# Second layer's attention matrix formed in transposed orientation, with the key-softmax normalisation moved ahead of the product

A Trainium2 kernel in raw Bass, reviewed for correctness before it was run.

## The reference

~~~python
import numpy as np
import jax
import jax.numpy as jnp
def _softmax(x, axis=-1):
    return jax.nn.softmax(x, axis=axis)
def _gelu(x):
    return jax.nn.gelu(x, approximate=True)
def _silu(x):
    return jax.nn.silu(x)
def _sigmoid(x):
    return jax.nn.sigmoid(x)
def _layernorm(x, axis=-1, eps=1e-05):
    m = jnp.mean(x, axis=axis, keepdims=True)
    v = jnp.var(x, axis=axis, keepdims=True)
    return (x - m) / jnp.sqrt(v + eps)
def _scatter_add(tgt, idx, src, axis=0):
    return tgt.at[idx].add(src)
def _segment_sum(src, seg, n):
    return jax.ops.segment_sum(src, seg, n)
kernel_name = 'mk_cond_seq_d2_seqx_r4_29a394'
def setup_inputs(seed: int=0):
    np.random.seed(seed)
    _w = jnp.asarray
    def _rec_inputs():
        import jax
        import jax.numpy as jnp
        _rk = jax.random.key(seed)
        x = 7.22e-05 + 1 * jax.random.normal(jax.random.fold_in(_rk, 1), (16, 256, 256), jnp.float32)
        _lenS = 256 - jax.random.randint(jax.random.fold_in(_rk, 7), (16,), 0, max(1, 256 // 4) + 1, jnp.int32)
        _lenS2 = 256 - jax.random.randint(jax.random.fold_in(_rk, 8), (16,), 0, max(1, 256 // 4) + 1, jnp.int32)
        cond_2048 = 0.00782532 + 1.00527 * jax.random.normal(jax.random.fold_in(_rk, 11), (16, 512), jnp.float32)
        _validS = jnp.arange(256)[None, :] < _lenS[:, None]
        _validS2 = jnp.arange(256)[None, :] < _lenS2[:, None]
        _causal = jnp.tril(jnp.ones((256, 256), dtype=bool))
        mask_BxSx1_fk1 = jnp.where(jnp.ones((16, 256, 1), dtype=bool), 1.0, 0.0).astype(jnp.float32)
        mask_BxS_ik0 = jnp.where(jnp.broadcast_to(_validS[:, :], (16, 256)), 0, 1).astype(jnp.int32)
        return (x, cond_2048, mask_BxSx1_fk1, mask_BxS_ik0)
    x, cond_2048, mask_BxSx1_fk1, mask_BxS_ik0 = _rec_inputs()
    def _L0_cond_setup():
        import jax, jax.numpy as jnp
        import numpy as np
        B, T, D, H, TE = (4, 512, 256, 8, 512)
        EPS = 1e-05
        def _ln(x, w, b):
            m = jnp.mean(x, axis=-1, keepdims=True)
            v = jnp.mean((x - m) ** 2, axis=-1, keepdims=True)
            return (x - m) * jax.lax.rsqrt(v + EPS) * w + b
        key = jax.random.key(seed)
        ks = jax.random.split(key, 16)
        s = 0.02
        inp = {'x': jax.random.normal(ks[0], (B, T, D), jnp.float32), 'emb': jax.random.normal(ks[1], (B, TE), jnp.float32), 'src_mask': (jax.random.uniform(ks[2], (B, T, 1)) > 0.2).astype(jnp.float32), 'num_head': H, 'ln_w': jnp.ones((D,), jnp.float32), 'ln_b': jnp.zeros((D,), jnp.float32), 'Wq': jax.random.normal(ks[3], (D, D), jnp.float32) * s, 'bq': jnp.zeros((D,), jnp.float32), 'Wk': jax.random.normal(ks[4], (D, D), jnp.float32) * s, 'bk': jnp.zeros((D,), jnp.float32), 'Wv': jax.random.normal(ks[5], (D, D), jnp.float32) * s, 'bv': jnp.zeros((D,), jnp.float32), 'W_emb': jax.random.normal(ks[6], (TE, 2 * D), jnp.float32) * s, 'b_emb': jnp.zeros((2 * D,), jnp.float32), 'ln2_w': jnp.ones((D,), jnp.float32), 'ln2_b': jnp.zeros((D,), jnp.float32), 'W_out': jax.random.normal(ks[7], (D, D), jnp.float32) * s, 'b_out': jnp.zeros((D,), jnp.float32)}
        return inp
    _L0_cond_all = _L0_cond_setup()
    _L0_cond_in = {k: v for k, v in _L0_cond_all.items() if k in ('ln_w', 'ln_b', 'Wq', 'bq', 'Wk', 'bk', 'Wv', 'bv', 'W_emb', 'b_emb', 'ln2_w', 'ln2_b', 'W_out', 'b_out')}
    del _L0_cond_all
    def _L1_cond_setup():
        import jax, jax.numpy as jnp
        import numpy as np
        H = 16
        LN_EPS = 1e-05
        def _layernorm(x, scale, bias):
            mu = jnp.mean(x, axis=-1, keepdims=True)
            var = jnp.var(x, axis=-1, keepdims=True)
            return (x - mu) * jax.lax.rsqrt(var + LN_EPS) * scale + bias
        key = jax.random.key(seed)
        ks = jax.random.split(key, 8)
        B, T, D, E = (4, 1024, 256, 512)
        s = 0.02
        return {'x': jax.random.normal(ks[0], (B, T, D), jnp.float32), 'emb': jax.random.normal(ks[1], (B, E), jnp.float32), 'src_mask': jax.random.randint(ks[2], (B, T), 0, 2).astype(jnp.int32), 'norm_scale': jnp.ones((D,), jnp.float32), 'norm_bias': jnp.zeros((D,), jnp.float32), 'Wq': jax.random.normal(ks[3], (D, D), jnp.float32) * s, 'bq': jnp.zeros((D,), jnp.float32), 'Wk': jax.random.normal(ks[4], (D, D), jnp.float32) * s, 'bk': jnp.zeros((D,), jnp.float32), 'Wv': jax.random.normal(ks[5], (D, D), jnp.float32) * s, 'bv': jnp.zeros((D,), jnp.float32), 'film_emb_W': jax.random.normal(ks[6], (E, 2 * D), jnp.float32) * s, 'film_emb_b': jnp.zeros((2 * D,), jnp.float32), 'film_norm_scale': jnp.ones((D,), jnp.float32), 'film_norm_bias': jnp.zeros((D,), jnp.float32), 'film_out_W': jax.random.normal(ks[7], (D, D), jnp.float32) * s, 'film_out_b': jnp.zeros((D,), jnp.float32)}
    _L1_cond_all = _L1_cond_setup()
    _L1_cond_in = {k: v for k, v in _L1_cond_all.items() if k in ('norm_scale', 'norm_bias', 'Wq', 'bq', 'Wk', 'bk', 'Wv', 'bv', 'film_emb_W', 'film_emb_b', 'film_norm_scale', 'film_norm_bias', 'film_out_W', 'film_out_b')}
    del _L1_cond_all
    return {'x': x, 'cond_2048': cond_2048, 'mask_BxSx1_fk1': mask_BxSx1_fk1, 'mask_BxS_ik0': mask_BxS_ik0, 'L0_cond_ln_w': _L0_cond_in['ln_w'], 'L0_cond_ln_b': _L0_cond_in['ln_b'], 'L0_cond_Wq': _L0_cond_in['Wq'], 'L0_cond_bq': _L0_cond_in['bq'], 'L0_cond_Wk': _L0_cond_in['Wk'], 'L0_cond_bk': _L0_cond_in['bk'], 'L0_cond_Wv': _L0_cond_in['Wv'], 'L0_cond_bv': _L0_cond_in['bv'], 'L0_cond_W_emb': _L0_cond_in['W_emb'], 'L0_cond_b_emb': _L0_cond_in['b_emb'], 'L0_cond_ln2_w': _L0_cond_in['ln2_w'], 'L0_cond_ln2_b': _L0_cond_in['ln2_b'], 'L0_cond_W_out': _L0_cond_in['W_out'], 'L0_cond_b_out': _L0_cond_in['b_out'], 'L1_cond_norm_scale': _L1_cond_in['norm_scale'], 'L1_cond_norm_bias': _L1_cond_in['norm_bias'], 'L1_cond_Wq': _L1_cond_in['Wq'], 'L1_cond_bq': _L1_cond_in['bq'], 'L1_cond_Wk': _L1_cond_in['Wk'], 'L1_cond_bk': _L1_cond_in['bk'], 'L1_cond_Wv': _L1_cond_in['Wv'], 'L1_cond_bv': _L1_cond_in['bv'], 'L1_cond_film_emb_W': _L1_cond_in['film_emb_W'], 'L1_cond_film_emb_b': _L1_cond_in['film_emb_b'], 'L1_cond_film_norm_scale': _L1_cond_in['film_norm_scale'], 'L1_cond_film_norm_bias': _L1_cond_in['film_norm_bias'], 'L1_cond_film_out_W': _L1_cond_in['film_out_W'], 'L1_cond_film_out_b': _L1_cond_in['film_out_b']}
def reference(x, cond_2048, mask_BxSx1_fk1, mask_BxS_ik0, L0_cond_ln_w, L0_cond_ln_b, L0_cond_Wq, L0_cond_bq, L0_cond_Wk, L0_cond_bk, L0_cond_Wv, L0_cond_bv, L0_cond_W_emb, L0_cond_b_emb, L0_cond_ln2_w, L0_cond_ln2_b, L0_cond_W_out, L0_cond_b_out, L1_cond_norm_scale, L1_cond_norm_bias, L1_cond_Wq, L1_cond_bq, L1_cond_Wk, L1_cond_bk, L1_cond_Wv, L1_cond_bv, L1_cond_film_emb_W, L1_cond_film_emb_b, L1_cond_film_norm_scale, L1_cond_film_norm_bias, L1_cond_film_out_W, L1_cond_film_out_b):
    import jax
    import jax.numpy as jnp
    def _L0_cond_ref(x, emb, src_mask, num_head, ln_w, ln_b, Wq, bq, Wk, bk, Wv, bv, W_emb, b_emb, ln2_w, ln2_b, W_out, b_out):
        import jax, jax.numpy as jnp
        import numpy as np
        B, T, D, H, TE = (4, 512, 256, 8, 512)
        EPS = 1e-05
        def _ln(x, w, b):
            m = jnp.mean(x, axis=-1, keepdims=True)
            v = jnp.mean((x - m) ** 2, axis=-1, keepdims=True)
            return (x - m) * jax.lax.rsqrt(v + EPS) * w + b
        b, t, d = x.shape
        h = num_head
        dh = d // h
        xn = _ln(x, ln_w, ln_b)
        q = xn @ Wq + bq
        k = xn @ Wk + bk + (1.0 - src_mask) * -1000000.0
        q = jax.nn.softmax(q.reshape(b, t, h, dh), axis=-1)
        k = jax.nn.softmax(k.reshape(b, t, h, dh), axis=1)
        v = ((xn @ Wv + bv) * src_mask).reshape(b, t, h, dh)
        att = jnp.einsum('bnhd,bnhl->bhdl', k, v)
        y = jnp.einsum('bnhd,bhdl->bnhl', q, att).reshape(b, t, d)
        emb_out = (jax.nn.silu(emb) @ W_emb + b_emb)[:, None, :]
        scale, shift = jnp.split(emb_out, 2, axis=2)
        hh = _ln(y, ln2_w, ln2_b) * (1.0 + scale) + shift
        hh = jax.nn.silu(hh) @ W_out + b_out
        return x + hh
    def _L1_cond_ref(x, emb, src_mask, norm_scale, norm_bias, Wq, bq, Wk, bk, Wv, bv, film_emb_W, film_emb_b, film_norm_scale, film_norm_bias, film_out_W, film_out_b):
        import jax, jax.numpy as jnp
        import numpy as np
        H = 16
        LN_EPS = 1e-05
        def _layernorm(x, scale, bias):
            mu = jnp.mean(x, axis=-1, keepdims=True)
            var = jnp.var(x, axis=-1, keepdims=True)
            return (x - mu) * jax.lax.rsqrt(var + LN_EPS) * scale + bias
        B, T, D = x.shape
        dh = D // H
        xn = _layernorm(x, norm_scale, norm_bias)
        q = xn @ Wq + bq
        k = xn @ Wk + bk
        v = xn @ Wv + bv
        mask = (src_mask == 1)[:, :, None]
        k = jnp.where(mask, -jnp.inf, k)
        v = jnp.where(mask, 0.0, v)
        q = q.reshape(B, T, H, dh).transpose(0, 2, 1, 3)
        k = k.reshape(B, T, H, dh).transpose(0, 2, 1, 3)
        v = v.reshape(B, T, H, dh).transpose(0, 2, 1, 3)
        q = jax.nn.softmax(q, axis=-1)
        k = jax.nn.softmax(k, axis=2)
        attn = jnp.einsum('bhse,bhsd->bhed', k, v)
        y = jnp.einsum('bhtd,bhed->bhte', q, attn)
        y = y.transpose(0, 2, 1, 3).reshape(B, T, D)
        emb_out = jax.nn.silu(emb) @ film_emb_W + film_emb_b
        scale, shift = jnp.split(emb_out, 2, axis=-1)
        h = _layernorm(y, film_norm_scale, film_norm_bias) * (1.0 + scale[:, None, :]) + shift[:, None, :]
        h = jax.nn.silu(h) @ film_out_W + film_out_b
        return x + h
    x = _L0_cond_ref(x, cond_2048, mask_BxSx1_fk1, 8, L0_cond_ln_w, L0_cond_ln_b, L0_cond_Wq, L0_cond_bq, L0_cond_Wk, L0_cond_bk, L0_cond_Wv, L0_cond_bv, L0_cond_W_emb, L0_cond_b_emb, L0_cond_ln2_w, L0_cond_ln2_b, L0_cond_W_out, L0_cond_b_out)
    x = _L1_cond_ref(x, cond_2048, mask_BxS_ik0, L1_cond_norm_scale, L1_cond_norm_bias, L1_cond_Wq, L1_cond_bq, L1_cond_Wk, L1_cond_bk, L1_cond_Wv, L1_cond_bv, L1_cond_film_emb_W, L1_cond_film_emb_b, L1_cond_film_norm_scale, L1_cond_film_norm_bias, L1_cond_film_out_W, L1_cond_film_out_b)
    return x
_drawn_inputs = setup_inputs
def setup_inputs(seed=0):
    import zlib
    import numpy as np
    out = dict(_drawn_inputs(seed))
    spreads = {'L0_cond_ln_w': (1.0, 0.6),
     'L0_cond_ln_b': (0.0, 0.1),
     'L0_cond_bq': (0.0, 0.8),
     'L0_cond_bk': (0.0, 2.0),
     'L0_cond_bv': (0.0, 0.1),
     'L0_cond_b_emb': (0.0, 0.1),
     'L0_cond_ln2_w': (1.0, 0.2),
     'L0_cond_ln2_b': (0.0, 0.463),
     'L0_cond_b_out': (0.0, 0.1),
     'L1_cond_norm_scale': (1.0, 0.6),
     'L1_cond_norm_bias': (0.0, 0.3),
     'L1_cond_bq': (0.0, 0.607),
     'L1_cond_bk': (0.0, 2.0),
     'L1_cond_bv': (0.0, 0.1),
     'L1_cond_film_emb_b': (0.0, 0.273),
     'L1_cond_film_norm_scale': (1.0, 0.2),
     'L1_cond_film_norm_bias': (0.0, 0.358),
     'L1_cond_film_out_b': (0.0, 0.1)}
    factors = {'L0_cond_Wq': 8.0, 'L0_cond_Wk': 8.0, 'L1_cond_Wk': 4.21}
    for name, (base, spread) in spreads.items():
        noise = np.random.default_rng([zlib.crc32(name.encode()), seed]).standard_normal(out[name].shape)
        drawn = base * np.exp(spread * noise) if base else spread * noise
        out[name] = jnp.asarray(drawn.astype(out[name].dtype))
    for name, factor in factors.items():
        out[name] = (out[name] * factor).astype(out[name].dtype)
    return out
~~~

## The kernel before

This version passed the check below.

Parts that the change does not touch are left out, as marked.

~~~python
from contextlib import ExitStack
import concourse.bass as bass
from concourse import mybir
P = 128
ACT = mybir.ActivationFunctionType
ALU = mybir.AluOpType
F32 = mybir.dt.float32
F16 = mybir.dt.float16
I32 = mybir.dt.int32
AX_X = mybir.AxisListType.X
EPS = 1e-5
Z_SCALE = 256.0
W_SCALE = 64.0
G_SCALE = 64.0
QKV_SCALE = Z_SCALE * W_SCALE
OUT_SCALE = G_SCALE * W_SCALE * 2.0
MASK0 = 1.0e6
MASK1 = 1.0e30
BIG = 3.0e38
class Step:
    def __init__(self, base, front, layer=None):
        self.base, self.front, self.layer = base, front, layer
        self.static = layer is None
class Item:
    def __init__(self, step, back, sequences, layers):
        k = step.front - back
        self.index = step.base + k
        self.parity = k % 2
        self.static = step.static
        self.exists = not step.static or 0 <= k < sequences * layers
        self.layer = k // sequences if step.static else step.layer
        self.sequence = self.index - self.layer * sequences
        self.first_two = step.static and k < 2
        self.starts_layer = step.static and k % sequences == 0
        self.after_layer1 = self.layer == 1 and not self.starts_layer
        self.next_exists = not step.static or k < sequences * layers - 1
def two_layers(nc, x, cond_t, mask0_row, mask1_row, mask0_col, mask1_col, identity, indicators,
               columns, rows, w_in, w_emb, w_out, out):
    B, S, D = x.shape
    L = w_in.shape[0]
    TE = w_emb.shape[1]
    T, C, EC = S // P, D // P, TE // P
    DH = (32, 16)
    HEADS = [D // d for d in DH]
    HC = [P // d for d in DH]
    N = T * D
    LAST = B * L
# ... lines 48 to 50 left out
    mask_dram = nc.dram_tensor("mask_rows", (L, B, S), F32, kind="Internal").ap()
    ctx = ExitStack()
    with ctx:
        def sb(name, shape, dt=F32):
            return ctx.enter_context(nc.sbuf_tensor(name, shape, dt))
        def pair(name, shape, dt=F32):
            return [sb(f"{name}{i}", shape, dt) for i in range(2)]
        def bank(name):
            return ctx.enter_context(nc.psum_tensor(name, [P, 512], F32))
        def sem(name):
            return ctx.enter_context(nc.semaphore(name))
# ... lines 62 to 92 left out
        act_first = sb("act_first", [P, T])
        x_stats, x_mv, x_rstd = pair("x_stats", [P, T * 6]), pair("x_mv", [P, T * 2]), pair("x_rstd", [P, T])
        x_ve, y_ve, x_nm, x_shift = (pair(n, [P, T]) for n in ("x_ve", "y_ve", "x_nm", "x_shift"))
        z, z_hi, z_lo = pair("z", [P, N]), pair("z_hi", [P, N], F16), pair("z_lo", [P, N], F16)
        m_row, k_add = pair("m_row", [P, S]), pair("k_add", [P, C * S])
        k_neg, k_neg_max, k_sum = pair("k_neg", [P, C * S]), pair("k_neg_max", [P, C]), pair("k_sum", [P, C])
        ek, ek_row = pair("ek", [P, C * S]), pair("ek_row", [P, N])
        q_max, q_sub, eq = pair("q_max", [P, T * 16]), pair("q_sub", [P, N]), pair("eq", [P, N])
        eq_t, v = pair("eq_t", [P, C * S]), pair("v", [P, N])
        vcol = pair("vcol", [P, T])
        k_rsum, att_s = pair("k_rsum", [P, C]), pair("att_s", [P, C * P])
        att_e = [pair(f"att_e{l}_", [P, C * (P + HC[l])]) for l in range(L)]
        x_plus = pair("x_plus", [P, N])
        y_rsum, y_n = pair("y_rsum", [P, T * 16]), pair("y_n", [P, N])
        y_stats, y_mv, y_rstd = pair("y_stats", [P, T * 6]), pair("y_mv", [P, T * 2]), pair("y_rstd", [P, T])
        y_nm, y_shift, y_z = pair("y_nm", [P, T]), pair("y_shift", [P, T]), pair("y_z", [P, N])
        icol = pair("icol", [P, 2 * C])
        h, th, g = pair("h", [P, N]), pair("th", [P, N]), pair("g", [P, N])
        g_hi, g_lo = pair("g_hi", [P, N], F16), pair("g_lo", [P, N], F16)
        ps_zk = bank("ps_zk")
        ps_qv = [bank(f"ps_qv{t}") for t in range(T)]
        ps_eo = bank("ps_eo")
        ps_qy = bank("ps_qy")
        ps_att = bank("ps_att")
        ps_y = [bank(f"ps_y{t}") for t in range(T)]
        const_in, cond_in, col_in, mask_in = map(sem, ("const_in", "cond_in", "col_in", "mask_in"))
        w_in_s = [sem(f"w_in{l}") for l in range(L)]
        rows_in = [sem(f"rows_in{l}") for l in range(L)]
# ... lines 121 to 123 left out
        mask_rows_made, mask_rows_out = sem("mask_rows_made"), sem("mask_rows_out")
        ln_b_ready, lnw_ready, w_hi_made, w_ready = map(sem, ("ln_b_ready", "lnw_ready", "w_hi_made", "w_ready"))
        wo_hi_made, wo_ready = map(sem, ("wo_hi_made", "wo_ready"))
        rows_done, rows_made, rows_hi_made = map(sem, ("rows_done", "rows_made", "rows_hi_made"))
        rows_ready, ck_done, ck_made, ck_ready = map(sem, ("rows_ready", "ck_done", "ck_made", "ck_ready"))
        film_done, film_made, film_mixed, item_col_ready = map(
            sem, ("film_done", "film_made", "film_mixed", "item_col_ready"))
        cond_tanh, cond_silu, vmask_made = map(sem, ("cond_tanh", "cond_silu", "vmask_made"))
        neg_half_made, sel_cleared, sel_made, ind_made, block_mask_made = map(
            sem, ("neg_half_made", "sel_cleared", "sel_made", "ind_made", "block_mask_made"))
        x_bn, x_stats_ready, x_powered, x_shift_ready, z_ready = map(
            sem, ("x_bn", "x_stats_ready", "x_powered", "x_shift_ready", "z_ready"))
        zt_done, z_hi_ready, z_lo_ready = map(sem, ("zt_done", "z_hi_ready", "z_lo_ready"))
        k_done, k_add_ready, k_neg_ready, ek_ready = map(sem, ("k_done", "k_add_ready", "k_neg_ready", "ek_ready"))
        qv_done = [sem(f"qv{t}_done") for t in range(T)]
        q_max_ready, q_sub_ready, v_ready, eq_ready = map(sem, ("q_max_ready", "q_sub_ready", "v_ready", "eq_ready"))
        eqt_done, ekr_done, ek_row_ready, eq_t_ready = map(sem, ("eqt_done", "ekr_done", "ek_row_ready", "eq_t_ready"))
        k_rsum_ready, att_done, att_s_ready, att_t_done, att_t_ready = map(
            sem, ("k_rsum_ready", "att_done", "att_s_ready", "att_t_done", "att_t_ready"))
        y_done, y_rsum_ready, y_n_ready, y_bn, y_stats_ready = map(
            sem, ("y_done", "y_rsum_ready", "y_n_ready", "y_bn", "y_stats_ready"))
        y_powered, y_shift_ready, y_z_ready, yzt_done = map(
            sem, ("y_powered", "y_shift_ready", "y_z_ready", "yzt_done"))
        vcol_ready, icol_ready, h_ready, th_ready, g_ready, g_hi_ready, g_lo_ready = map(
            sem, ("vcol_ready", "icol_ready", "h_ready", "th_ready", "g_ready", "g_hi_ready", "g_lo_ready"))
        x_plus_ready, o_done, x_new, out_out = map(sem, ("x_plus_ready", "o_done", "x_new", "out_out"))
        block = ctx.enter_context(nc.Block())
        def wait_apart(engine, item, *waits):
            if not item.static:
                for _, value in waits:
                    engine.compute_val(value)
# ... lines 155 to 170 left out
        def at(step, back):
            return Item(step, back, B, L)
        def part(tile, i, width=D):
            return tile[:, i * width:(i + 1) * width]
        @block.sync
        def _(sp):
            def load(tile, source, sem):
                sp.dma_start(tile, source).then_inc(sem, 16)
            def load_chunked(tile, source, chunks, sem):
                load(tile[:, :].rearrange("p (c n) -> p c n", c=chunks), source.rearrange("(c p) n -> p c n", p=P), sem)
            def load_sequences(first, n, sem):
# ... lines 182 to 223 left out
        def _(act):
            act.dma_start(x_all[:, 0:N].rearrange("p (t f) -> p t f", t=T), x_dram[:, 0]).then_inc(x_in[0], 16)
            act.dma_start(ident[:, :], identity).then_inc(const_in, 16)
            act.dma_start(head_ind[:, :], indicators).then_inc(const_in, 16)
            act.dma_start(x_all[:, N:2 * N].rearrange("p (t f) -> p t f", t=T), x_dram[:, 1]).then_inc(x_in[1], 16)
# ... lines 229 to 233 left out
            def cond_half_tanh():
                act.wait_ge(cond_in, 48)
                nc.scalar.activation(cond_t2[:, :], cond[:, :], ACT.Tanh, scale=0.5).then_inc(cond_tanh, 1)
            def weights_high(l):
                W = 3 * D
                act.wait_ge(lnw_ready, l + 1)
                act.wait_ge(w_in_s[l], 16)
                for c in range(C):
                    nc.scalar.activation(part(w_hi[l], c, W), part(w_raw[l], c, W), ACT.Copy,
                                         scale=lnw[l][:, c:c + 1]).then_inc(w_hi_made, 1)
            def row_biases_high(l):
                act.wait_ge(rows_made, l + 1)
# ... lines 246 to 248 left out
            def out_weights_high(l):
                act.wait_ge(w_late_in[l], 32)
                nc.scalar.activation(wo_hi[l][:, :], wo_raw[l][:, :], ACT.Copy, scale=W_SCALE).then_inc(wo_hi_made, 1)
            def z_high(a):
                j, p = a.index, a.parity
                act.wait_ge(zt_done, j + 1)
                if not a.first_two:
                    act.wait_ge(qv_done[T - 1], j - 1)
                nc.scalar.activation(z_hi[p][:, :], ps_zk[:, :], ACT.Copy, scale=Z_SCALE).then_inc(z_hi_ready, 1)
            def exps_turned(a):
                j, p = a.index, a.parity
                act.wait_ge(eqt_done, j + 1)
                if not a.first_two:
                    act.wait_ge(y_done, j - 1)
                nc.scalar.activation(eq_t[p][:, :], ps_qy[:, :], ACT.Copy).then_inc(eq_t_ready, 1)
                act.wait_ge(ekr_done, j + 1)
                nc.scalar.activation(ek_row[p][:, :], ps_eo[:, :], ACT.Copy).then_inc(ek_row_ready, 1)
            def exp_k(a):
                j, p = a.index, a.parity
                act.wait_ge(k_neg_ready, j + 1)
                if not a.first_two:
                    act.wait_ge(ekr_done, j - 1)
                    act.wait_ge(k_rsum_ready, j - 1)
                for c in range(C):
                    last = nc.scalar.activation(part(ek[p], c), part(k_neg[p], c), ACT.Exp, scale=-1.0,
                                                bias=k_neg_max[p][:, c:c + 1], accum_out=k_sum[p][:, c:c + 1])
                last.then_inc(ek_ready, 1)
            def exp_q(a):
                j, p = a.index, a.parity
                act.wait_ge(q_sub_ready, T * j + T)
                if not a.first_two:
                    act.wait_ge(eqt_done, j - 1)
                nc.scalar.activation(eq[p][:, :], q_sub[p][:, :], ACT.Exp, scale=1.0 / QKV_SCALE).then_inc(eq_ready, 1)
            def condition(a):
                j, p = a.index, a.parity
                act.wait_ge(yzt_done, j + 1)
                act.wait_ge(icol_ready, j + 1)
                if not a.first_two:
                    act.wait_ge(g_ready, j - 1)
                for c in range(C):
                    last = nc.scalar.activation(part(h[p], c), part(ps_qy, c), ACT.Identity,
                                                scale=icol[p][:, 2 * c:2 * c + 1], bias=icol[p][:, 2 * c + 1:2 * c + 2])
                last.then_inc(h_ready, 1)
                act.wait_ge(h_ready, j + 1)
                nc.scalar.activation(th[p][:, :], h[p][:, :], ACT.Tanh, scale=0.5).then_inc(th_ready, 1)
            def g_high(a):
                j, p = a.index, a.parity
                act.wait_ge(g_ready, j + 1)
                if not a.first_two:
                    act.wait_ge(o_done, j - 1)
                nc.scalar.activation(g_hi[p][:, :], g[p][:, :], ACT.Copy, scale=G_SCALE).then_inc(g_hi_ready, 1)
            def att_turned(a):
                j, p = a.index, a.parity
                act.wait_ge(att_t_done, j - B + 1)
                dst = att_e[1][p][:, :].rearrange("p (c n) -> p c n", c=C)[:, :, 0:P]
                nc.scalar.activation(dst, ps_att[:, C * P:2 * C * P].rearrange("p (c n) -> p c n", c=C), ACT.Copy)\
                  .then_inc(att_t_ready, 1)
            def normalise(a):
                j, p = a.index, a.parity
                act.wait_ge(x_shift_ready, j + 1)
                if not a.first_two:
                    act.wait_ge(zt_done, j - 1)
                for t in range(T):
                    last = nc.scalar.activation(part(z[p], t), x_all[:, bass.ds(a.sequence * N + t * D, D)], ACT.Identity,
                                                scale=x_rstd[p][:, t:t + 1], bias=x_shift[p][:, t:t + 1])
                last.then_inc(z_ready, 1)
            def v_masked(a, t):
                j, p = a.index, a.parity
                act.wait_ge(q_sub_ready, T * j + t + 1)
                if t == 0:
                    act.wait_ge(vcol_ready, j + 1)
                    if not a.first_two:
                        act.wait_ge(att_done, j - 1)
                nc.scalar.activation(part(v[p], t), ps_qv[t][:, D:2 * D], ACT.Copy, scale=vcol[p][:, t:t + 1])\
                  .then_inc(v_ready, 1)
            def step(s):
                f, tz, pr, aa, o = (at(s, back) for back in range(5))
                if aa.exists:
                    exps_turned(aa)
                if tz.exists:
                    z_high(tz)
                if o.exists:
                    condition(o)
                if aa.exists and aa.layer == 1:
                    att_turned(aa)
                if o.exists:
                    g_high(o)
                if pr.exists:
                    v_masked(pr, 0)
                    exp_k(pr)
                if f.exists:
                    normalise(f)
                if pr.exists:
                    exp_q(pr)
                    v_masked(pr, 1)
                if s.static and s.front == 0:
                    weights_high(0)
                    cond_half_tanh()
                if s.static and s.front == 1:
                    row_biases_high(0)
                if s.static and s.front == 2:
                    out_weights_high(0)
# ... lines 351 to 357 left out
        def _(pool):
            pool.wait_ge(neg_half_made, 1)
            def indicators_in_place():
                pool.wait_ge(const_in, 32)
                first = 0
                for l in range(L):
                    for p in range(2):
                        for c in range(C):
                            base = c * (P + HC[l]) + P
                            last = pool.tensor_copy(att_e[l][p][:, base:base + HC[l]], head_ind[:, first:first + HC[l]])
                    first += HC[l]
                last.then_inc(ind_made, 1)
            def scale_and_shift(a, mv, ve, nm, rstd, shift, powered, done):
                j, p = a.index, a.parity
                pool.tensor_scalar(ve[p][:, :], mv[p][:, 1:2 * T:2], EPS, 1.0, ALU.add, ALU.mult)
                pool.tensor_scalar(nm[p][:, :], mv[p][:, 0:2 * T:2], -1.0, 0.0, ALU.mult, ALU.add).then_inc(powered, 1)
                pool.wait_ge(powered, 2 * j + 1)
                pool.tensor_tensor(rstd[p][:, :], ve[p][:, :], neg_half[:, :], ALU.pow).then_inc(powered, 1)
                pool.wait_ge(powered, 2 * j + 2)
                pool.tensor_tensor(shift[p][:, :], nm[p][:, :], rstd[p][:, :], ALU.mult).then_inc(done, 1)
            def x_scale(a):
                j, p = a.index, a.parity
# ... lines 380 to 446 left out
        def _(dve):
# ... lines 448 to 485 left out
            def weight_scale(l):
                vec.tensor_scalar(lnw[l][:, :], col[:, 18 * l:18 * l + C], W_SCALE, None, ALU.mult).then_inc(lnw_ready, 1)
            def layer_weights(l):
                W = 3 * D
# ... lines 490 to 494 left out
            def out_weights(l):
                dve.wait_ge(wo_hi_made, l + 1)
                vec.scalar_tensor_tensor(wo_lo[l][:, :], wo_raw[l][:, :], W_SCALE, wo_hi[l][:, :],
                                         ALU.mult, ALU.subtract).then_inc(wo_ready, 1)
            def k_bias(l, bank):
                dve.wait_ge(ck_done, l + 1)
                vec.tensor_tensor(ck[l][:, :], bank[:, 0:C], col[:, 18 * l + 4:18 * l + 6], ALU.add).then_inc(ck_made, 1)
                dve.wait_ge(ck_made, l + 1)
                vec.tensor_scalar(ck[l][:, :], ck[l][:, :], QKV_SCALE, None, ALU.mult).then_inc(ck_ready, 1)
            def row_biases(l, bank):
                dve.wait_ge(rows_done, l + 1)
# ... lines 506 to 510 left out
            def row_biases_low(l):
                dve.wait_ge(rows_hi_made, l + 1)
                vec.scalar_tensor_tensor(bias_hi_lo[l][32:64, :], bias_row[32:64, :], W_SCALE,
                                         bias_hi_lo[l][32:64, :], ALU.mult, ALU.subtract).then_inc(rows_ready, 1)
            def silu_cond():
                dve.wait_ge(cond_tanh, 1)
# ... lines 517 to 560 left out
            def k_shift(a):
# ... lines 562 to 564 left out
                for c in range(C):
                    last = vec.tensor_tensor_reduce(out=part(k_neg[p], c), in0=part(ps_zk, c), in1=part(k_add[p], c),
                                                    scale=-1.0 / QKV_SCALE, scalar=BIG, op0=ALU.add, op1=ALU.min,
                                                    accum_out=k_neg_max[p][:, c:c + 1])
                last.then_inc(k_neg_ready, 1)
# ... lines 570 to 574 left out
            def q_shift(a, t):
                j, p, l = a.index, a.parity, a.layer
                dve.wait_ge(q_max_ready, T * j + t + 1)
                if t == 0 and not a.first_two:
                    dve.wait_ge(eq_ready, j - 1)
                q = ps_qv[t][:, 0:D].rearrange("p (h d) -> p h d", d=DH[l])
                q_m = q_max[p][:, t * 16:t * 16 + HEADS[l]]
                vec.tensor_tensor(part(q_sub[p], t).rearrange("p (h d) -> p h d", d=DH[l]), q,
                                  q_m.unsqueeze(2).to_broadcast([P, HEADS[l], DH[l]]), ALU.subtract)\
                   .then_inc(q_sub_ready, 1)
            def k_sums(a):
                j, p = a.index, a.parity
                dve.wait_ge(ek_ready, j + 1)
                vec.reciprocal(k_rsum[p][:, :], k_sum[p][:, :]).then_inc(k_rsum_ready, 1)
            def att_scale(a):
                j, p, l = a.index, a.parity, a.layer
                dve.wait_ge(k_rsum_ready, j + 1)
                dve.wait_ge(att_done, j + 1)
                if not a.first_two:
                    dve.wait_ge(y_done, j - 1)
                for c in range(C):
                    base = c * (P + HC[l])
                    dst = att_e[l][p][:, base:base + P] if l == 0 else part(att_s[p], c, P)
                    last = vec.scalar_tensor_tensor(dst, part(ps_att, c, P), k_rsum[p][:, c:c + 1],
                                                    block_mask[l][:, :], ALU.mult, ALU.mult)
                last.then_inc(att_s_ready, 1)
            def y_views(a):
                W = P + HC[a.layer]
                y = [ps_y[t][:, 0:C * W].rearrange("p (c n) -> p c n", c=C) for t in range(T)]
                r = [y_rsum[a.parity][:, t * 16:t * 16 + HEADS[a.layer]].rearrange("p (c n) -> p c n", c=C)
                     for t in range(T)]
                return [v[:, :, 0:P] for v in y], [v[:, :, P:W] for v in y], r
            def y_sums(a):
                dve.wait_ge(y_done, a.index + 1)
                _, sums, r = y_views(a)
# ... lines 610 to 612 left out
            def y_divide(a):
                j, p, l = a.index, a.parity, a.layer
                y, _, r = y_views(a)
                dve.wait_ge(y_rsum_ready, j + 1)
                if not a.first_two:
                    dve.wait_ge(y_z_ready, j - 1)
                for t in range(T):
                    last = vec.tensor_tensor(part(y_n[p], t).rearrange("p (c h d) -> p c h d", c=C, d=DH[l]),
                                             y[t].rearrange("p c (h d) -> p c h d", d=DH[l]),
                                             r[t].unsqueeze(3).to_broadcast([P, C, HC[l], DH[l]]), ALU.mult)
                last.then_inc(y_n_ready, 1)
            def y_statistics(a):
# ... lines 625 to 635 left out
            def gate(a):
                j, p = a.index, a.parity
                dve.wait_ge(th_ready, j + 1)
                vec.scalar_tensor_tensor(g[p][:, :], th[p][:, :], 1.0, h[p][:, :], ALU.add, ALU.mult).then_inc(g_ready, 1)
            def g_low(a):
                j, p = a.index, a.parity
                dve.wait_ge(g_hi_ready, j + 1)
                vec.scalar_tensor_tensor(g_lo[p][:, :], g[p][:, :], G_SCALE, g_hi[p][:, :], ALU.mult, ALU.subtract)\
                   .then_inc(g_lo_ready, 1)
            def residual(a):
                j = a.index
                dve.wait_ge(o_done, j + 1)
                dve.wait_ge(x_plus_ready, j + 1)
                vec.scalar_tensor_tensor(x_all[:, bass.ds(a.sequence * N, N)], ps_eo[:, :], 1.0 / OUT_SCALE,
                                         x_plus[a.parity][:, :], ALU.mult, ALU.add).then_inc(x_new, 1)
            constants()
            for l in range(L):
                ln_bias(l)
                weight_scale(l)
            def step(s):
                f, tz, pr, aa, o = (at(s, back) for back in range(5))
                if aa.exists:
                    k_sums(aa)
                if f.exists:
                    x_statistics(f)
                    x_aggregate(f)
                if s.static and s.front == 0:
                    mask_rows()
                    block_masks()
                    k_bias(0, ps_y[0])
                if s.static and s.front == 1:
                    layer_weights(0)
                if pr.exists:
                    q_maximum(pr, 0)
                    q_shift(pr, 0)
                if tz.exists:
                    z_low(tz)
                if aa.exists:
                    att_scale(aa)
                if o.exists:
                    gate(o)
                if pr.exists:
                    q_maximum(pr, 1)
                if o.exists:
                    g_low(o)
                if aa.exists:
                    y_sums(aa)
                    y_divide(aa)
                    y_statistics(aa)
                    y_aggregate(aa)
                if pr.exists:
                    q_shift(pr, 1)
                if o.exists:
                    residual(o)
                if s.static and s.front == 1:
                    value_masks()
                    row_biases(0, ps_att)
                    row_biases_low(0)
                if tz.exists:
# ... lines 695 to 699 left out
                if s.static and s.front == 3:
                    out_weights(0)
                    row_biases(1, ps_att)
                if s.static and s.front == 4:
                    row_biases_low(1)
                    k_bias(1, ps_att)
                    layer_weights(1)
                if s.static and s.front == 5:
# ... lines 708 to 710 left out
                if s.static and s.front == B + 2:
                    film_columns(1, ps_att, C * P)
            steps(dve, step)
        @block.tensor
        def _(pe):
            mm, turn = nc.tensor.matmul, nc.tensor.transpose
            W = 3 * D
            def row_bias_products(l, bank):
                if l:
                    pe.wait_ge(w_in_s[l], 16)
                    pe.wait_ge(att_s_ready, 1)
                for c in range(C):
                    last = mm(bank[:, :], ln_b[l][:, c * P:(c + 1) * P], w_raw[l][:, c * W + D:(c + 1) * W],
                              start=(c == 0), stop=(c == C - 1))
                last.then_inc(rows_done, 1)
            def k_bias_products(l, bank):
                if l:
                    pe.wait_ge(att_s_ready, 2)
                else:
                    pe.wait_ge(w_in_s[l], 16)
                    pe.wait_ge(ln_b_ready, L)
                for d in range(C):
                    for c in range(C):
                        last = mm(bank[:, d:d + 1], w_raw[l][:, c * W + d * P:c * W + (d + 1) * P],
                                  ln_b[l][:, c * P:c * P + 1], start=(c == 0), stop=(c == C - 1))
                last.then_inc(ck_done, 1)
            def film_products(l, bank, first, parts):
# ... lines 738 to 741 left out
                for e in parts:
                    for c in range(EC):
                        last = mm(bank[:, first + e * B:first + (e + 1) * B],
                                  wemb[l][:, c * 2 * D + e * P:c * 2 * D + (e + 1) * P],
                                  cond_s[:, c * B:(c + 1) * B], start=(c == 0), stop=(c == EC - 1))
                    last.then_inc(film_done, 1)
            def turn_z(a):
                j, p = a.index, a.parity
                pe.wait_ge(z_ready, j + 1)
                if not (a.static and a.index == 0):
                    pe.wait_ge(k_neg_ready, j)
                for c in range(C):
                    for t in range(T):
                        last = turn(ps_zk[:, c * S + t * P:c * S + (t + 1) * P],
                                    z[p][:, t * D + c * P:t * D + (c + 1) * P], ident[:, :])
                last.then_inc(zt_done, 1)
            def project_k(a):
# ... lines 759 to 761 left out
                    pe.wait_ge(w_ready, l + 1)
                for d in range(C):
                    n = 0
                    for c in range(C):
                        for w, zz in ((w_hi, z_hi), (w_hi, z_lo), (w_lo, z_hi)):
                            last = mm(part(ps_zk, d), w[l][:, c * W + d * P:c * W + (d + 1) * P], part(zz[p], c),
                                      start=(n == 0), stop=(n == 3 * C - 1))
                            n += 1
                last.then_inc(k_done, 1)
            def project_qv(a, t, between=None):
                j, p, l = a.index, a.parity, a.layer
                if a.starts_layer and t == 0:
                    pe.wait_ge(rows_ready, l + 1)
                    pe.wait_ge(sel_made, 1)
                if not (a.static and a.index == 0):
                    pe.wait_ge(v_ready, T * (j - 1) + t + 1)
                n = 0
                for c in range(C):
                    for zz, w in ((z_hi, w_hi), (z_hi, w_lo), (z_lo, w_hi)):
                        last = mm(ps_qv[t][:, :], zz[p][:, c * S + t * P:c * S + (t + 1) * P], w[l][:, c * W + D:(c + 1) * W],
                           start=(n == 0), stop=(n == 3 * C - 1))
                        if n == 0:
                            mm(ps_qv[t][:, :], sel_q[:, :], bias_hi_lo[l][:, :], start=False, stop=False)
                        n += 1
                    if c == 0 and between:
                        between()
                last.then_inc(qv_done[t], 1)
            def turn_exps(a):
                j, p = a.index, a.parity
                pe.wait_ge(eq_ready, j + 1)
                if not a.first_two:
                    pe.wait_ge(h_ready, j - 1)
                for c in range(C):
                    for t in range(T):
                        last = turn(ps_qy[:, c * S + t * P:c * S + (t + 1) * P],
                                    eq[p][:, t * D + c * P:t * D + (c + 1) * P], ident[:, :])
                last.then_inc(eqt_done, 1)
                pe.wait_ge(ek_ready, j + 1)
                if not a.first_two:
                    pe.wait_ge(x_new, j - 1)
                for t in range(T):
                    for c in range(C):
                        last = turn(ps_eo[:, t * D + c * P:t * D + (c + 1) * P],
                                    ek[p][:, c * S + t * P:c * S + (t + 1) * P], ident[:, :])
                last.then_inc(ekr_done, 1)
            def attend(a):
                j, p, l = a.index, a.parity, a.layer
                pe.wait_ge(ek_row_ready, j + 1)
                pe.wait_ge(v_ready, T * j + T)
                if a.static and a.index in (0, 1):
                    pe.wait_ge(rows_made, a.index + 1)
                if a.static and a.index == 2:
                    pe.wait_ge(ck_made, 2)
                if a.static and a.index == B:
                    pe.wait_ge(film_made, 2)
                if not (a.static and a.index == 0):
                    if a.after_layer1:
                        pe.wait_ge(att_t_ready, j - B)
                    else:
                        pe.wait_ge(att_s_ready, j)
                for c in range(C):
                    for t in range(T):
                        last = mm(part(ps_att, c, P), ek_row[p][:, t * D + c * P:t * D + (c + 1) * P],
                                  v[p][:, t * D + c * P:t * D + (c + 1) * P], start=(t == 0), stop=(t == T - 1))
                last.then_inc(att_done, 1)
            def turn_att(a):
                j, p = a.index, a.parity
                pe.wait_ge(att_s_ready, j + 1)
                for c in range(C):
                    last = turn(part(ps_att, C + c, P), part(att_s[p], c, P), ident[:, :])
                last.then_inc(att_t_done, 1)
            def attention_out(a):
                j, p, l = a.index, a.parity, a.layer
                E = P + HC[l]
                pe.wait_ge(eq_t_ready, j + 1)
                if l == 0:
                    pe.wait_ge(att_s_ready, j + 1)
                else:
                    pe.wait_ge(att_t_ready, j - B + 1)
                if a.static and a.index == 0:
                    pe.wait_ge(ind_made, 1)
                    pe.wait_ge(film_made, 1)
                else:
                    pe.wait_ge(y_n_ready, j)
                for t in range(T):
                    for c in range(C):
                        last = mm(part(ps_y[t], c, E), eq_t[p][:, c * S + t * P:c * S + (t + 1) * P],
                                  part(att_e[l][p], c, E), start=True, stop=True)
                last.then_inc(y_done, 1)
            def turn_y(a):
# ... lines 852 to 855 left out
                for c in range(C):
                    for t in range(T):
                        last = turn(ps_qy[:, c * S + t * P:c * S + (t + 1) * P],
                                    y_z[p][:, t * D + c * P:t * D + (c + 1) * P], ident[:, :])
                last.then_inc(yzt_done, 1)
            def project_out(a):
# ... lines 862 to 867 left out
                for t in range(T):
                    n = 0
                    for c in range(C):
                        for gg, w in ((g_hi, wo_hi), (g_hi, wo_lo), (g_lo, wo_hi)):
                            last = mm(part(ps_eo, t), gg[p][:, c * S + t * P:c * S + (t + 1) * P], part(w[l], c),
                                      start=(n == 0), stop=(n == 3 * C - 1))
                            n += 1
# ... lines 875 to 877 left out
            def step(s):
                tz, pr, aa, o = (at(s, back) for back in range(1, 5))
                if pr.exists:
                    project_qv(pr, 0)
                if aa.exists:
                    turn_exps(aa)
                if tz.exists:
                    turn_z(tz)
                if s.static and s.front == 1:
                    row_bias_products(0, ps_att)
                if o.exists:
                    turn_y(o)
                if aa.exists:
                    attend(aa)
                turns = aa.exists and aa.layer == 1
                if pr.exists:
                    project_qv(pr, 1, (lambda: turn_att(aa)) if turns else None)
                elif turns:
                    turn_att(aa)
                if aa.exists:
                    attention_out(aa)
                if tz.exists:
                    project_k(tz)
                if s.static and B <= s.front <= B + 2:
                    film_products(1, ps_att, C * P, ((0, 1), (2,), (3,))[s.front - B])
                if o.exists:
                    project_out(o)
                if s.static and s.front == 2:
                    film_products(0, ps_y[0], 0, range(2 * C))
                if s.static and s.front == 3:
                    row_bias_products(1, ps_att)
                if s.static and s.front == 4:
                    k_bias_products(1, ps_att)
            steps(pe, step)
def kernel(**inputs):
# ... lines 913 to 916 left out
    P, B, S = 128, f["x"].shape[0], f["x"].shape[1]
# ... lines 918 to 946 left out
    aps = {n: nc.dram_tensor(f"in_{n}", a.shape, mybir.dt.from_np(a.dtype), kind="ExternalInput").ap()
           for n, a in arrays.items()}
    out = nc.dram_tensor("out_0", f["x"].shape, F32, kind="ExternalOutput").ap()
# ... lines 950 to 953 left out
~~~

## The change

In layer 1 the attention product was computed as key by value, scaled and masked, turned on the tensor engine, and copied back by the scalar engine. This version swaps the matmul operands, so the product comes out in the orientation that the output matmul needs. The key normalisation would then lie along the free axis, so the scalar engine multiplies `ek` in place by `k_rsum` while keys are still on partitions. The reciprocal moves one pipeline stage earlier, and the turn, its copy, `att_s` and two semaphores go away.

~~~diff
--- before.py
+++ after.py
@@ -31,9 +31,8 @@
         self.layer = k // sequences if step.static else step.layer
         self.sequence = self.index - self.layer * sequences
         self.first_two = step.static and k < 2
         self.starts_layer = step.static and k % sequences == 0
-        self.after_layer1 = self.layer == 1 and not self.starts_layer
         self.next_exists = not step.static or k < sequences * layers - 1
 def two_layers(nc, x, cond_t, mask0_row, mask1_row, mask0_col, mask1_col, identity, indicators,
                columns, rows, w_in, w_emb, w_out, out):
     B, S, D = x.shape
@@ -99,9 +98,9 @@
         ek, ek_row = pair("ek", [P, C * S]), pair("ek_row", [P, N])
         q_max, q_sub, eq = pair("q_max", [P, T * 16]), pair("q_sub", [P, N]), pair("eq", [P, N])
         eq_t, v = pair("eq_t", [P, C * S]), pair("v", [P, N])
         vcol = pair("vcol", [P, T])
-        k_rsum, att_s = pair("k_rsum", [P, C]), pair("att_s", [P, C * P])
+        k_rsum = pair("k_rsum", [P, C])
         att_e = [pair(f"att_e{l}_", [P, C * (P + HC[l])]) for l in range(L)]
         x_plus = pair("x_plus", [P, N])
         y_rsum, y_n = pair("y_rsum", [P, T * 16]), pair("y_n", [P, N])
         y_stats, y_mv, y_rstd = pair("y_stats", [P, T * 6]), pair("y_mv", [P, T * 2]), pair("y_rstd", [P, T])
@@ -137,10 +136,10 @@
         k_done, k_add_ready, k_neg_ready, ek_ready = map(sem, ("k_done", "k_add_ready", "k_neg_ready", "ek_ready"))
         qv_done = [sem(f"qv{t}_done") for t in range(T)]
         q_max_ready, q_sub_ready, v_ready, eq_ready = map(sem, ("q_max_ready", "q_sub_ready", "v_ready", "eq_ready"))
         eqt_done, ekr_done, ek_row_ready, eq_t_ready = map(sem, ("eqt_done", "ekr_done", "ek_row_ready", "eq_t_ready"))
-        k_rsum_ready, att_done, att_s_ready, att_t_done, att_t_ready = map(
-            sem, ("k_rsum_ready", "att_done", "att_s_ready", "att_t_done", "att_t_ready"))
+        k_rsum_ready, ek_scaled, att_done, att_e_ready = map(
+            sem, ("k_rsum_ready", "ek_scaled", "att_done", "att_e_ready"))
         y_done, y_rsum_ready, y_n_ready, y_bn, y_stats_ready = map(
             sem, ("y_done", "y_rsum_ready", "y_n_ready", "y_bn", "y_stats_ready"))
         y_powered, y_shift_ready, y_z_ready, yzt_done = map(
             sem, ("y_powered", "y_shift_ready", "y_z_ready", "yzt_done"))
@@ -296,14 +295,14 @@
                 act.wait_ge(g_ready, j + 1)
                 if not a.first_two:
                     act.wait_ge(o_done, j - 1)
                 nc.scalar.activation(g_hi[p][:, :], g[p][:, :], ACT.Copy, scale=G_SCALE).then_inc(g_hi_ready, 1)
-            def att_turned(a):
-                j, p = a.index, a.parity
-                act.wait_ge(att_t_done, j - B + 1)
-                dst = att_e[1][p][:, :].rearrange("p (c n) -> p c n", c=C)[:, :, 0:P]
-                nc.scalar.activation(dst, ps_att[:, C * P:2 * C * P].rearrange("p (c n) -> p c n", c=C), ACT.Copy)\
-                  .then_inc(att_t_ready, 1)
+            def scale_exp_k(a):
+                j, p = a.index, a.parity
+                act.wait_ge(k_rsum_ready, j + 1)
+                for c in range(C):
+                    last = nc.scalar.activation(part(ek[p], c), part(ek[p], c), ACT.Copy, scale=k_rsum[p][:, c:c + 1])
+                last.then_inc(ek_scaled, 1)
             def normalise(a):
                 j, p = a.index, a.parity
                 act.wait_ge(x_shift_ready, j + 1)
                 if not a.first_two:
@@ -328,17 +327,17 @@
                 if tz.exists:
                     z_high(tz)
                 if o.exists:
                     condition(o)
-                if aa.exists and aa.layer == 1:
-                    att_turned(aa)
                 if o.exists:
                     g_high(o)
                 if pr.exists:
                     v_masked(pr, 0)
                     exp_k(pr)
                 if f.exists:
                     normalise(f)
+                if pr.exists and pr.layer == 1:
+                    scale_exp_k(pr)
                 if pr.exists:
                     exp_q(pr)
                     v_masked(pr, 1)
                 if s.static and s.front == 0:
@@ -587,18 +586,23 @@
                 dve.wait_ge(ek_ready, j + 1)
                 vec.reciprocal(k_rsum[p][:, :], k_sum[p][:, :]).then_inc(k_rsum_ready, 1)
             def att_scale(a):
                 j, p, l = a.index, a.parity, a.layer
-                dve.wait_ge(k_rsum_ready, j + 1)
                 dve.wait_ge(att_done, j + 1)
+                if l == 0:
+                    dve.wait_ge(k_rsum_ready, j + 1)
                 if not a.first_two:
                     dve.wait_ge(y_done, j - 1)
-                for c in range(C):
-                    base = c * (P + HC[l])
-                    dst = att_e[l][p][:, base:base + P] if l == 0 else part(att_s[p], c, P)
-                    last = vec.scalar_tensor_tensor(dst, part(ps_att, c, P), k_rsum[p][:, c:c + 1],
-                                                    block_mask[l][:, :], ALU.mult, ALU.mult)
-                last.then_inc(att_s_ready, 1)
+                if l == 0:
+                    for c in range(C):
+                        base = c * (P + HC[l])
+                        last = vec.scalar_tensor_tensor(att_e[l][p][:, base:base + P], part(ps_att, c, P),
+                                                        k_rsum[p][:, c:c + 1], block_mask[l][:, :], ALU.mult, ALU.mult)
+                else:
+                    last = vec.tensor_tensor(att_e[l][p][:, :].rearrange("p (c n) -> p c n", c=C)[:, :, 0:P],
+                                             ps_att[:, 0:C * P].rearrange("p (c n) -> p c n", c=C),
+                                             block_mask[l][:, :].unsqueeze(1).to_broadcast([P, C, P]), ALU.mult)
+                last.then_inc(att_e_ready, 1)
             def y_views(a):
                 W = P + HC[a.layer]
                 y = [ps_y[t][:, 0:C * W].rearrange("p (c n) -> p c n", c=C) for t in range(T)]
                 r = [y_rsum[a.parity][:, t * 16:t * 16 + HEADS[a.layer]].rearrange("p (c n) -> p c n", c=C)
@@ -653,10 +657,8 @@
                 ln_bias(l)
                 weight_scale(l)
             def step(s):
                 f, tz, pr, aa, o = (at(s, back) for back in range(5))
-                if aa.exists:
-                    k_sums(aa)
                 if f.exists:
                     x_statistics(f)
                     x_aggregate(f)
                 if s.static and s.front == 0:
@@ -680,8 +682,11 @@
                     g_low(o)
                 if aa.exists:
                     y_sums(aa)
                     y_divide(aa)
+                if pr.exists:
+                    k_sums(pr)
+                if aa.exists:
                     y_statistics(aa)
                     y_aggregate(aa)
                 if pr.exists:
                     q_shift(pr, 1)
@@ -717,16 +722,16 @@
             W = 3 * D
             def row_bias_products(l, bank):
                 if l:
                     pe.wait_ge(w_in_s[l], 16)
-                    pe.wait_ge(att_s_ready, 1)
+                    pe.wait_ge(att_e_ready, 1)
                 for c in range(C):
                     last = mm(bank[:, :], ln_b[l][:, c * P:(c + 1) * P], w_raw[l][:, c * W + D:(c + 1) * W],
                               start=(c == 0), stop=(c == C - 1))
                 last.then_inc(rows_done, 1)
             def k_bias_products(l, bank):
                 if l:
-                    pe.wait_ge(att_s_ready, 2)
+                    pe.wait_ge(att_e_ready, 2)
                 else:
                     pe.wait_ge(w_in_s[l], 16)
                     pe.wait_ge(ln_b_ready, L)
                 for d in range(C):
@@ -767,9 +772,9 @@
                             last = mm(part(ps_zk, d), w[l][:, c * W + d * P:c * W + (d + 1) * P], part(zz[p], c),
                                       start=(n == 0), stop=(n == 3 * C - 1))
                             n += 1
                 last.then_inc(k_done, 1)
-            def project_qv(a, t, between=None):
+            def project_qv(a, t):
                 j, p, l = a.index, a.parity, a.layer
                 if a.starts_layer and t == 0:
                     pe.wait_ge(rows_ready, l + 1)
                     pe.wait_ge(sel_made, 1)
@@ -782,10 +787,8 @@
                            start=(n == 0), stop=(n == 3 * C - 1))
                         if n == 0:
                             mm(ps_qv[t][:, :], sel_q[:, :], bias_hi_lo[l][:, :], start=False, stop=False)
                         n += 1
-                    if c == 0 and between:
-                        between()
                 last.then_inc(qv_done[t], 1)
             def turn_exps(a):
                 j, p = a.index, a.parity
                 pe.wait_ge(eq_ready, j + 1)
@@ -795,9 +798,12 @@
                     for t in range(T):
                         last = turn(ps_qy[:, c * S + t * P:c * S + (t + 1) * P],
                                     eq[p][:, t * D + c * P:t * D + (c + 1) * P], ident[:, :])
                 last.then_inc(eqt_done, 1)
-                pe.wait_ge(ek_ready, j + 1)
+                if a.layer == 0:
+                    pe.wait_ge(ek_ready, j + 1)
+                else:
+                    pe.wait_ge(ek_scaled, j - B + 1)
                 if not a.first_two:
                     pe.wait_ge(x_new, j - 1)
                 for t in range(T):
                     for c in range(C):
@@ -814,31 +820,21 @@
                     pe.wait_ge(ck_made, 2)
                 if a.static and a.index == B:
                     pe.wait_ge(film_made, 2)
                 if not (a.static and a.index == 0):
-                    if a.after_layer1:
-                        pe.wait_ge(att_t_ready, j - B)
-                    else:
-                        pe.wait_ge(att_s_ready, j)
+                    pe.wait_ge(att_e_ready, j)
+                left, right = (ek_row, v) if l == 0 else (v, ek_row)
                 for c in range(C):
                     for t in range(T):
-                        last = mm(part(ps_att, c, P), ek_row[p][:, t * D + c * P:t * D + (c + 1) * P],
-                                  v[p][:, t * D + c * P:t * D + (c + 1) * P], start=(t == 0), stop=(t == T - 1))
+                        tile = slice(t * D + c * P, t * D + (c + 1) * P)
+                        last = mm(part(ps_att, c, P), left[p][:, tile], right[p][:, tile],
+                                  start=(t == 0), stop=(t == T - 1))
                 last.then_inc(att_done, 1)
-            def turn_att(a):
-                j, p = a.index, a.parity
-                pe.wait_ge(att_s_ready, j + 1)
-                for c in range(C):
-                    last = turn(part(ps_att, C + c, P), part(att_s[p], c, P), ident[:, :])
-                last.then_inc(att_t_done, 1)
             def attention_out(a):
                 j, p, l = a.index, a.parity, a.layer
                 E = P + HC[l]
                 pe.wait_ge(eq_t_ready, j + 1)
-                if l == 0:
-                    pe.wait_ge(att_s_ready, j + 1)
-                else:
-                    pe.wait_ge(att_t_ready, j - B + 1)
+                pe.wait_ge(att_e_ready, j + 1)
                 if a.static and a.index == 0:
                     pe.wait_ge(ind_made, 1)
                     pe.wait_ge(film_made, 1)
                 else:
@@ -888,13 +884,10 @@
                 if o.exists:
                     turn_y(o)
                 if aa.exists:
                     attend(aa)
-                turns = aa.exists and aa.layer == 1
                 if pr.exists:
-                    project_qv(pr, 1, (lambda: turn_att(aa)) if turns else None)
-                elif turns:
-                    turn_att(aa)
+                    project_qv(pr, 1)
                 if aa.exists:
                     attention_out(aa)
                 if tz.exists:
                     project_k(tz)
~~~

## The check

The check is the build for the chip, then a run in the instruction-level simulator with its race detector on. The run must end, and the outputs must be finite and agree with the reference within bounds. The ways it can end:

A. it passes
B. a data race: two accesses to the same memory (SBUF, PSUM or DRAM) that nothing orders, a PSUM bank conflict among them
C. a semaphore race: a wait that different increments can meet, or an increment or clear that is not ordered with a wait and can change what the wait sees
D. deadlock or hang: instructions wait on each other for ever, whether the build finds the cycle, the simulator stops, or the run times out
E. NaN or inf turns up in an output or on the way
F. wrong values: finite, but they differ from the reference by more than the check allows
G. a read of memory that was never written or still holds another tile's data, or an access out of bounds
H. the build refuses the kernel: no space, an operand or instruction that the hardware rules do not allow, or a check of the builder such as low-precision accumulation
I. the chip stops the program with an error

## The review, before the run

**Algebra.** The old layer 1 built `att_s[e, d]` from `ek_row` and `v`, scaled row e, masked it and turned it to `[d, e]`. The new `left, right = (v, ek_row)` gives `[d, e]` directly. The factor `k_rsum[e]` is already in `ek`, where e is the partition and `scale=k_rsum[p][:, c:c + 1]` applies. A block-diagonal mask is symmetric. The row sums come from `eq_t` and the indicator columns, so they are unaffected. Layer 0 keeps its old path.

**`ek[p]`.** The writers are `exp_k(j)` and `scale_exp_k(j)`, both on the scalar engine. The in-place read needs more than program order. `act.wait_ge(k_rsum_ready, j + 1)` supplies it, because `k_sums(j)` first waits `ek_ready, j + 1`. The tensor engine reads after `pe.wait_ge(ek_scaled, j - B + 1)`. Item 16 waits for 1 and item 31 for 16, against 16 increments. Reuse by `exp_k(j)` waits `ekr_done, j - 1`, which follows the turn of j-2 and hence its scaling.

**`k_rsum[p]`.** `k_sums(j)` now writes one stage earlier.
- Layer 0 reader: `att_scale(j-2)` ran in the previous step. `y_sums(j-2)` in that step waited for `y_done`, which follows `att_e_ready`.
- Layer 1 reader: `scale_exp_k(j-2)` → `ek_scaled` → `ekr_done` → `exp_k(j)` → `ek_ready` → `k_sums(j)`. This chain is closed.
- The layer 0 read after write on the vector engine keeps `dve.wait_ge(k_rsum_ready, j + 1)`. The Trainium skill's page "VectorE: DVE Perf Modes" says the engine's drain alone would not make such a read safe.

**`k_sum[p]`.** `exp_k` still waits `k_rsum_ready, j - 1`. Orderings inherited from the old `ek_ready` wait survive, because the same wait now comes earlier in the vector stream.

**`att_e[1][p]`.** The vector engine now writes it. `y_done, j - 1` protects the previous reader, and `attention_out` waits `att_e_ready, j + 1`. Indicator columns are disjoint and written once.

**`ps_att`.** `attend(j)` waits `att_e_ready, j`, so the vector read of the whole previous result is finished before the bank is overwritten. Film products use columns from `C * P` while `aa` is still layer 0. `attend(B)` waits `film_made, 2`. The scalar engine no longer touches this bank.

**Counts.** `att_e_ready` and `k_rsum_ready` rise once per item, 32 in all. Every item passes the `pr` stage, so the last items have their reciprocals although `pr` no longer exists in the last two drain steps. Loop steps hold items of one layer, and `j - B + 1` was already used as a wait value on this engine.

**Deadlock, the riskiest question.** `k_sums(pr)` now stands mid-step on the vector engine and waits for `exp_k(pr)` of the same step.
- Ahead of `exp_k(pr)`, the scalar engine needs `gate(o)`, `q_shift(pr, 0)`, and tensor work up to `turn_y(o)`. The vector parts precede `k_sums`.
- `y_sums(aa)` needs `attention_out(aa)`. That needs `exps_turned(aa)`, `att_scale(aa)` and earlier-step values, never `scale_exp_k(pr)`.
- `scale_exp_k(pr)` then holds `exp_q(pr)`, whose other input `q_shift(pr, 1)` does not wait on it.
- `turn_exps` of the next step needs `ek_scaled` from this step.

One edge is not visible: `v_masked(pr, 0)` waits `vcol_ready`. If its producer followed work that needs `y_aggregate(aa)` of the same step, a cycle would form. That order would already have held `exp_k` back until late in every step, so it is unlikely.

**Operands.** The new `tensor_tensor` has one PSUM input, one SBUF input and two free dimensions. Its `to_broadcast([P, C, P])` has stride 0, a form used in `q_shift`. `ACT.Copy` with a column scale is used in `v_masked`. The strided destination was already used by the removed copy.

**Numerics.** Scaled exponentials stay within about [0, 1], and one extra fp32 rounding is harmless. The maximum key contributes about 1 to each sum, so no reciprocal blows up.

Least trusted place: the new position of `k_sums(pr)` against the unseen order on the pool engine.

Chances: A 0.87, B 0.03, C 0.01, D 0.04, E 0.005, F 0.02, G 0.01, H 0.01, I 0.005.

Forecast: A.

## The result

The version passed the check.

## Why

The version passed, so the task is to show what carries each risky place. No earlier try and no run with a part left out is shown; every slip below is not run.

**Orientation and scale.** `attention_out` contracts over the partitions of `att_e` with `eq_t`, so layer 1 needs value features d on partitions and key features e on columns. `left, right = (ek_row, v) if l == 0 else (v, ek_row)` gives that. A `[P, 1]` scale after the product would then follow d, while `k_rsum` belongs to e. It is therefore applied to `ek`, where e is still the partition: `scale=k_rsum[p][:, c:c + 1]`. Swapping operands while leaving the scale in `att_scale` would have given finite, wrong values.

**`ek[p]` in place.** `act.wait_ge(k_rsum_ready, j + 1)` follows `k_sums(j)`, which waits `ek_ready, j + 1`, so both `exp_k` instructions are complete. The turn waits `pe.wait_ge(ek_scaled, j - B + 1)`: item 16 waits for 1, item 31 for 16, and 16 increments exist. The earlier `eq_ready` wait in `turn_exps` also lies behind the scaling, since `scale_exp_k(pr)` precedes `exp_q(pr)` on the scalar engine. The next writer, `exp_k(j + 2)`, waits `ekr_done, j + 1`, that is, for item j's turn.

**`k_rsum[p]` one stage earlier.** In layer 0 the old reader `att_scale(j - 2)` has finished, because `y_sums(j - 2)` in the previous step waited for a `y_done` that follows `att_e_ready`. In layer 1 the chain runs `scale_exp_k(j - 2)`, `ek_scaled`, `ekr_done`, `exp_k(j)`, `ek_ready`, `k_sums(j)`.

**`ps_att`.** `attend(j)` waits `pe.wait_ge(att_e_ready, j)`, and in layer 1 the single `tensor_tensor` reads both halves before it increments. The same order is held a second time: `attention_out(j - 1)` stands earlier in the tensor engine's queue and also waits for `att_e_ready` to reach j, so a count one lower in `attend` alone would not by itself have opened a race.

**Queue order.** On the vector engine a step runs `q_shift(pr, 0)`, `att_scale(aa)`, `gate(o)`, `g_low(o)`, `y_divide(aa)`, then `k_sums(pr)`. On the scalar engine it runs `condition(o)`, `g_high(o)`, `v_masked(pr, 0)`, `exp_k(pr)`, then `scale_exp_k(pr)` and `exp_q(pr)`. `k_sums(pr)` waits for `exp_k(pr)`, whose vector-side predecessors `gate(o)` and `q_shift(pr, 0)` stand before `k_sums`. `y_divide(aa)` needs `attention_out(aa)`. From the scalar and vector engines that needs this step's `exps_turned(aa)` and `att_scale(aa)`, and otherwise, by the printed waits, results of earlier steps; the waits of `turn_y(o)`, which stands ahead of it, are left out.

Had `k_sums(pr)` taken the old place of `k_sums(aa)` at the head of the step, it would have stood before `gate(o)` and waited for `exp_k(pr)`. That stands behind `g_high(o)`, which waits for `gate(o)`: a deadlock. Likewise `scale_exp_k(pr)` placed before `exp_k(pr)` would wait for a reciprocal that needs the `ek_ready` behind it.

**Counts.** `k_rsum_ready` and `att_e_ready` each rise once per item. The reciprocal follows `pr`, and every item passes that stage, so the drain steps lack nothing.

**Not settled.** The producers of `vcol_ready` and of `icol_ready` (for which `condition(o)` waits, ahead of `exp_k(pr)`), much of the pool engine and `steps` are among the left-out lines. The pass says that no cycle arises there in this run, but not by which line. How close the values came to the bound is also not shown.

## On a chip

No chip run is shown, so time and numerics there remain open; the Trainium skill's page "ScalarE: Activation LUTs" measures `Exp` off by up to 165 ULP, and the margin of the check is not shown. By the code, the waits on `att_e_ready` keep `attend` from writing `ps_att` while `att_scale` reads it, which is the overlap that the skill's "PSUM — Partial Sum Buffer" page says ends in an error and wrong data on silicon.

## The review in hindsight

The forecast was right. The deciding step was the deadlock walk: it asked what stands ahead of `exp_k(pr)` on the scalar engine, found `gate(o)` and `q_shift(pr, 0)`, and noted that "The vector parts precede `k_sums`." It then checked the other direction, that `attention_out(aa)` never needs `scale_exp_k(pr)`. Together these close the visible loop between the two queues.

The chains for `ek[p]` and `k_rsum[p]` were also followed through both layers, and the `ek_scaled` count was checked at items 16 and 31.

One step was weaker than the rest. For `vcol_ready` the review wrote that the bad order "would already have held `exp_k` back until late in every step, so it is unlikely." That is a plausibility argument from speed: such an order would have been slow but legal before the change, and a cycle only after it. The lines that would settle it are left out, and the review did mark the place as its least trusted, so the doubt was placed correctly. It called this the one edge that is not visible, but the producer of `icol_ready`, for which `condition(o)` waits ahead of `exp_k(pr)`, is not printed either.

## What to carry to other kernels

When a producer moves to an earlier pipeline stage, list the queues of every engine involved for one step and check that nothing ahead of the awaited instruction needs, directly or through another queue, work that stands behind the new wait. Check again who last read the buffer it now overwrites sooner, separately for each layer or branch that has a different reader. When matmul operands are swapped, check which axis every per-partition scale follows afterwards, and move the scale to where its index is still the partition.
